# A change to a kernel

A Trainium2 kernel in raw Bass. Each change is traced through the code before it is run; then its result is given, and at the end why.

## The inputs

From the reference program:

~~~python
kernel_name = 'mk_early_fusion_d1_tok_img768_r4_8fd924'
~~~

The reference program's inputs, by name, type and shape:

~~~text
x: float32 [64, 96, 96, 3]
txt: float32 [64, 32, 192]
L0_tok_W: float32 [768, 192]
L0_tok_b: float32 [192]
L0_attn_Wq: float32 [192, 192]
L0_attn_Wk: float32 [192, 192]
L0_attn_Wv: float32 [192, 192]
L0_attn_Wo: float32 [192, 192]
L0_attn_proj: float32 [64, 16]
L0_ffn_in_weight: float32 [768, 192]
L0_ffn_in_bias: float32 [768]
L0_ffn_out_weight: float32 [768, 192]
~~~

## The kernel

This version passes the check below. Parts that the changes do not touch are left out, as marked.

~~~python
from contextlib import ExitStack
import numpy as np
import concourse.bass as bass
from concourse import mybir
from concourse.alu_op_type import AluOpType as ALU
F32 = mybir.dt.float32
F32R = mybir.dt.float32r
ACT = mybir.ActivationFunctionType
AX_X = mybir.AxisListType.X
P = 128
IMAGES, SIDE, CHANNELS, PATCH = 64, 96, 3, 16
GRID = SIDE // PATCH
PATCHES = GRID * GRID
TEXT = 32
SEQ = PATCHES + TEXT
DIM, HEADS = 192, 12
DH = DIM // HEADS
FEAT = 64
PATCH_DIM = PATCH * PATCH * CHANNELS
KC = PATCH_DIM // P
HID = 768
HC = HID // P
LN_EPS = 1e-5
KERNEL_EPS = 1e-4
REST = DIM - P
PAIRS = HEADS // 2
HALF = DIM // 2
VW = DH + 1
QUAD = 32
G = 4
GROUPS = IMAGES // G
GT = G * SEQ
EMB_TILES = IMAGES * PATCHES // P
SUB = 2
LOADS = 3
BODY = SUB * LOADS
ROUNDS = EMB_TILES // BODY
# ... lines 38 to 43 stand in the diff
    return max(value, 0) if isinstance(value, int) else value
class Weights:
    def __init__(self, nc, ctx):
        def sb(name, shape, dt=F32):
            return ctx.enter_context(nc.sbuf_tensor(name, shape, dt))
# ... lines 49 to 55 left out
        self.ident = sb("ident", [P, P])
        self.w1a_hi = sb("w1a_hi", [P, HID], F32R)
        self.w1a_lo = sb("w1a_lo", [P, HID], F32R)
        self.w1b_hi = sb("w1b_hi", [P, HID], F32R)
        self.w1b_lo = sb("w1b_lo", [P, HID], F32R)
        self.w2_parts = sb("w2_parts", [P, HC, 2, DIM], F32R)
        self.b1 = sb("b1_sb", [P, HC])
class Embedding:
    def __init__(self, nc, ctx, raw, acc, x_tiles, tok_w, tok_b, patches):
        def sb(name, shape, dt=F32):
            return ctx.enter_context(nc.sbuf_tensor(name, shape, dt))
        def sem(name):
            return ctx.enter_context(nc.semaphore(name))
        self.nc, self.raw, self.acc = nc, raw, acc
        self.x_tiles, self.tok_w, self.tok_b, self.patches = x_tiles, tok_w, tok_b, patches
        self.w_raw = sb("emb_w_raw", [P, KC, DIM])
        self.w_parts = sb("emb_w_parts", [P, KC, 2, DIM], F32R)
        self.bias = sb("emb_bias", [P, DIM])
        self.x_hi = sb("emb_x_hi", [P, RING, KC, P], F32R)
        self.x_lo = sb("emb_x_lo", [P, RING, KC, P], F32R)
        self.part = sb("emb_part", [P, RING, DIM])
# ... lines 77 to 85 left out
        self.stored = [sem(f"emb_stored{s}") for s in range(RING)]
    def sync_first(self, sp):
        def load(n):
            sp.dma_start(self.raw[n], self.x_tiles[n]).then_inc(self.loaded[n], 16)
# ... lines 90 to 94 left out
    def sync_tile(self, sp, r, u, more=True):
# ... lines 96 to 138 left out
    def tensor_tile(self, pe, r, u):
# ... lines 140 to 142 left out
        for c in range(KC):
# ... lines 144 to 146 left out
            last = self.nc.tensor.matmul(self.acc[s][:, 0:DIM], self.x_lo[:, s, c], self.w_parts[:, c, 0],
                                         start=False, stop=(c == KC - 1), skip_group_check=True)
        last.then_inc(self.mm_done, 1)
    def rounds(self, eng, tile, between=lambda: None):
        for u in range(BODY):
            tile(eng, 0, u)
        between()
# ... lines 154 to 160 stand in the diff
        def ps(name, shape):
            return ctx.enter_context(nc.psum_tensor(name, shape, F32))
        def sem(name):
            return ctx.enter_context(nc.semaphore(name))
        eps_tile = sb("eps_tile", [P, 1])
        pow_tile = sb("pow_tile", [SEQ, G])
        ln_eps = sb("ln_eps", [SEQ, G])
        h_in = sb("h_in", [SEQ, G, DIM])
        bn_st = sb("bn_st", [SEQ, G, 6])
        bn_mv = sb("bn_mv", [SEQ, G, 2])
        var_eps = sb("var_eps", [SEQ, G])
        rstd = sb("rstd", [SEQ, G])
        carrier = sb("carrier", [1, 1])
        xn = sb("xn", [SEQ, G, DIM])
        xt0 = sb("xt0", [P, 2, GT], F32R)
        xt1 = sb("xt1", [P, GT], F32R)
# ... lines 177 to 194 left out
        h_res = sb("h_res", [SEQ, G, DIM])
        h_out = sb("h_out", [SEQ, G, DIM])
        tr = [ps("tr0", [P, 512]), ps("tr1", [P, 512])]
        pj_banks = ps("pj", [P, 2, 512])
        pj = [pj_banks[:, 0], pj_banks[:, 1]]
        wide = ps("wide", [P, 4, 512])
        w0_raw, w1_raw, w1a_raw, w1b_raw = (kp_all[:, b] for b in range(G))
        w2_raw = qp[:].rearrange("p q t -> p (q t)")[:, 0:HC * DIM].rearrange("p (c n) -> p c n", c=HC)
        raw = [sb(f"emb_raw{n}", [P, KC, SUB * P])[:] for n in range(LOADS)]
# ... lines 204 to 207 left out
        const_pool = sem("const_pool")
# ... lines 209 to 213 left out
        ffn_weights = sem("ffn_weights")
        h_loaded = sem("h_loaded")
        stats = sem("stats")
        moments = sem("moments")
        var_ready = sem("var_ready")
        rstd_ready = sem("rstd_ready")
        xn_ready = sem("xn_ready")
        x_transposed = sem("x_transposed")
        xt_hi = sem("xt_hi")
        xt_lo = sem("xt_lo")
# ... lines 224 to 229 left out
        v_ready = sem("v_ready")
# ... lines 231 to 242 left out
        qp_exp = sem("qp_exp")
# ... lines 244 to 254 left out
        ot_lo = sem("ot_lo")
        wo_mm = sem("wo_mm")
# ... lines 257 to 268 stand in the diff
        def pipeline(eng, emit):
            def single(i):
                emit(i, i % 2, [0 <= i + d < GROUPS for d in (-2, -1, 0, 1, 2)])
            for i in range(LOOP_FROM):
                single(i)
# ... lines 274 to 280 stand in the diff
        def _(sp):
            def load_tokens(g, dst, done):
# ... lines 283 to 286 left out
            def load(g):
                sp.wait_ge(xn_ready, since(G * g))
                load_tokens(g, h_in, h_loaded)
# ... lines 290 to 295 stand in the diff
                for j in range(3):
                    for row in (0, 2):
# ... lines 298 to 326 left out
            for s in range(RING):
                sp.wait_ge(e.stored[s], 16 * EMB_TILES // RING)
            load_residual(0)
            def emit(i, par, exists):
# ... lines 331 to 349 stand in the diff
                nc.gpsimd.memset(v_aug[s][:], 1.0).then_inc(const_pool, 1)
            nc.gpsimd.memset(bounds[:], 0.0).then_inc(const_pool, 1)
            nc.gpsimd.memset(context[:], 0.0).then_inc(const_pool, 1)
# ... lines 353 to 388 left out
            def root(g):
                pool.wait_ge(moments, G * (g + 1))
                pool.wait_ge(xn_ready, since(G * g))
# ... lines 392 to 398 stand in the diff
                      (w2_raw, w.w2_parts[:, :, 0], w.w2_parts[:, :, 1]))
            for value, hi, lo in splits:
                chained(ffn_weights, nc.gpsimd.tensor_copy(hi, value))
                chained(ffn_weights, nc.gpsimd.tensor_tensor(lo, value, hi.bitcast(F32), ALU.subtract))
            root(1)
            def emit(i, par, exists):
# ... lines 405 to 410 stand in the diff
                        nc.gpsimd.tensor_tensor(kp[:, b], kp[:, b],
                                                eps_tile[0:SEQ].to_broadcast([SEQ, HEADS * FEAT]),
                                                ALU.add).then_inc(kp23_ready, 1)
                    for p in range(PAIRS):
                        pool.wait_ge(qp_exp, PAIRS * i + p + 1)
# ... lines 416 to 421 stand in the diff
                act.wait_ge(v_mm, since(G * g))
                act.wait_ge(x_transposed, 2 * g + 1)
                nc.scalar.activation(xt0[:, 0], pj[1][:, 0:GT], ACT.Copy).then_inc(xt_hi, 1)
                act.wait_ge(x_transposed, 2 * g + 2)
                nc.scalar.activation(xt1[0:REST], pj[0][0:REST, 0:GT], ACT.Copy).then_inc(xt_hi, 1)
# ... lines 427 to 465 left out
            def output_hi(g):
                act.wait_ge(wo_mm, since(G * g))
                act.wait_ge(o_transposed, 2 * g + 1)
                nc.scalar.activation(ot0[:, 0], pj[1][:, 0:GT], ACT.Copy).then_inc(ot_hi, 1)
                act.wait_ge(o_transposed, 2 * g + 2)
                nc.scalar.activation(ot1[0:REST], pj[0][0:REST, 0:GT], ACT.Copy).then_inc(ot_hi, 1)
            e.rounds(act, e.scalar_tile)
            for u in range(BODY):
                e.scalar_tile(act, ROUNDS - 1, u)
                if u == 2:
                    transposed_hi(0)
# ... lines 477 to 483 stand in the diff
                if prev:
                    copy_context(i - 1, 0)
                if cur:
                    for b in range(G):
# ... lines 488 to 493 stand in the diff
                    qk_parts(i + 1, 1 - par, range(4))
                if cur:
                    exp_k(i)
                    exp_q(i, (0, 1))
                if prev:
                    output_hi(i - 1)
# ... lines 500 to 505 stand in the diff
                dve.wait_ge(h_loaded, 32 * (g + 1))
                for b in range(G):
                    nc.vector.bn_stats(bn_st[:, b], h_in[:, b]).then_inc(stats, 1)
                dve.wait_ge(stats, G * (g + 1))
                nc.vector.memset(carrier[:], 0.0)
                for b in range(G):
                    nc.vector.bn_aggr(bn_mv[:, b], bn_st[:, b]).then_inc(moments, 1)
            def norm(g):
                dve.wait_ge(rstd_ready, g + 1)
                dve.wait_ge(x_transposed, since(2 * g))
                for b in range(G):
                    nc.vector.tensor_scalar(xn[:, b], h_in[:, b], bn_mv[:, b, 0:1], rstd[:, b:b + 1],
                                            ALU.subtract, ALU.mult).then_inc(xn_ready, 1)
            def transposed_lo(g):
                dve.wait_ge(xt_hi, 2 * g + 1)
                nc.vector.tensor_tensor(xt0[:, 1], pj[1][:, 0:GT], xt0[:, 0].bitcast(F32),
                                        ALU.subtract).then_inc(xt_lo, 1)
                dve.wait_ge(xt_hi, 2 * g + 2)
                nc.vector.tensor_tensor(xt1[REST:P], pj[0][0:REST, 0:GT], xt1[0:REST].bitcast(F32),
                                        ALU.subtract).then_inc(xt_lo, 1)
# ... lines 526 to 583 left out
            def output_lo(g):
                dve.wait_ge(wo_mm, since(G * g))
                dve.wait_ge(ot_hi, 2 * g + 1)
                nc.vector.tensor_tensor(ot0[:, 1], pj[1][:, 0:GT], ot0[:, 0].bitcast(F32),
                                        ALU.subtract).then_inc(ot_lo, 1)
# ... lines 589 to 600 stand in the diff
            take_moments(0)
            for u in range(BODY):
# ... lines 603 to 608 left out
                    qk_rests(0, (0, 1))
# ... lines 610 to 632 stand in the diff
                if nxt:
# ... lines 634 to 638 left out
                if nxt2:
# ... lines 640 to 646 stand in the diff
                pe.wait_ge(xn_ready, G * (g + 1))
                pe.wait_ge(v_ready, since(G * g))
                for cols, out in ((slice(0, P), pj[1]), (slice(P, DIM), pj[0][0:REST])):
                    for b in range(G):
                        last = nc.tensor.transpose(out[:, tok(b)], xn[:, b, cols], w.ident[0:SEQ, 0:SEQ])
                    last.then_inc(x_transposed, 1)
# ... lines 653 to 695 left out
            def transpose_o(g):
                pe.wait_ge(attn_ready, G * (g + 1))
                for cols, out in ((slice(0, P), pj[1]), (slice(P, DIM), pj[0][0:REST])):
                    for b in range(G):
                        last = nc.tensor.transpose(out[:, tok(b)], attn[:, b, cols], w.ident[0:SEQ, 0:SEQ])
                    last.then_inc(o_transposed, 1)
# ... lines 702 to 710 left out
            def diag_of(g, par):
                pe.wait_ge(maxed, 8 * g + 7)
                for c in range(4):
                    last = nc.tensor.matmul(wide[c * QUAD:(c + 1) * QUAD, 0, 0:GT], w.diag_w[:], qk_sq[par][:, c],
                                            start=True, stop=(c >= 2), skip_group_check=True)
                last.then_inc(diag_mm, 1)
            def transpose_bounds(g):
                pe.wait_ge(maxed, 8 * g + 8)
                for b in range(G):
                    nc.tensor.matmul(wide[0:2 * QUAD, 0, tok(b)], bounds[:, b, 0:2 * QUAD], w.ident[0:SEQ, 0:SEQ],
                                     start=False, stop=True, skip_group_check=True)
# ... lines 722 to 733 stand in the diff
                    if b == 0:
                        pe.wait_ge(nbk_ready, g + 1)
                    if b == 1:
                        pe.wait_ge(nbq_ready, g + 1)
# ... lines 738 to 744 stand in the diff
                    for a in range(2):
                        nc.tensor.matmul(banks[:, a], nb_k[:, tok(b)],
                                         w.sel[:, a * 3 * P:(a + 1) * 3 * P], start=True, stop=False,
                                         skip_group_check=True)
                        for j in range(3):
                            last = nc.tensor.matmul(banks[:, a, j * P:(j + 1) * P],
# ... lines 751 to 765 left out
            for u in range(BODY):
# ... lines 767 to 771 left out
                    pe.wait_ge(att_weights, 8)
# ... lines 773 to 779 stand in the diff
                    if prev:
# ... lines 781 to 789 stand in the diff
                    pe.wait_ge(stacked, 16 * 9 * (i + 1))
                    if prev2:
                        pe.wait_ge(res_ready, since(G * (i - 1)))
                    elif prev:
                        pe.wait_ge(qp_exp, since(PAIRS * i))
# ... lines 795 to 811 left out
                if cur:
# ... lines 813 to 818 stand in the diff
                if nxt:
# ... lines 820 to 829 left out
                    transpose_o(i - 1)
# ... lines 831 to 1070 stand in the diff
    a = {k: np.asarray(v) for k, v in inputs.items()}
# ... lines 1072 to 1074 left out
        "x_tiles": x,
# ... lines 1076 to 1093 left out
~~~

## The check

Each version is built for the chip and then run in the instruction-level simulator with its race detector on. The run must end, and the outputs must be finite and agree with the reference within bounds. A version can fail by a data race, a semaphore race, a deadlock, NaN or inf, wrong values, a read of memory that it has not written, or a refusal by the build. The simulator fills memory that was never written with NaN and refuses most reads of bytes that still belong to an earlier tile.

## Change 1, to the kernel above

~~~diff
--- before.py
+++ after.py
@@ -38,6 +38,7 @@
 RING = 3
 FT = 256
 F_ITERS = IMAGES * SEQ // FT
+TT = FT // P
 def split_passes(hi0, lo0, hi1, lo1, x_hi0, x_lo0, x_st1):
     return [(hi0, x_hi0), (lo0, x_hi0), (hi0, x_lo0), (hi1, x_st1), (lo1, x_st1[0:REST])]
 def since(value):
@@ -154,7 +155,217 @@
         with eng.Fori(1, ROUNDS - 1) as r:
             for u in range(BODY):
                 tile(eng, r, u)
-def attention_phase(nc, w, x_tiles, tok_w, tok_b, w_all, proj_t, w1_t, b1, w2, txt, patches, mixed):
+class FeedForward:
+    def __init__(self, nc, ctx, w, e, banks, mixed, mixed_stored, out):
+        def sb(name, shape, dt=F32):
+            return ctx.enter_context(nc.sbuf_tensor(name, shape, dt))
+        def sem(name):
+            return ctx.enter_context(nc.semaphore(name))
+        def cut(buffer, *sizes):
+            letters = " ".join("abcd"[:len(buffer.shape) - 1])
+            flat = buffer.rearrange(f"p {letters} -> p ({letters})")
+            ends = np.cumsum(sizes)
+            return [flat[:, int(end - size):int(end)] for size, end in zip(sizes, ends)]
+        def rows(piece):
+            return piece.rearrange("p (b d) -> p b d", b=TT)
+        self.nc, self.w, self.mixed_stored = nc, w, mixed_stored
+        row, wide_row = TT * DIM, HC * FT
+        h_in0, h_in1, xn = cut(e.raw[0], row, row, row)
+        h_res, part, h_out = cut(e.raw[1], row, row, row)
+        hid, = cut(e.raw[2], wide_row)
+        hid_hi, = cut(e.x_hi[:], wide_row)
+        hid_lo, = cut(e.x_lo[:], wide_row)
+        xt00, xt01, xt10, xt11 = cut(e.w_parts[:], 2 * FT, 2 * FT, FT, FT)
+        self.h_in = [rows(h_in0), rows(h_in1)]
+        self.xn = rows(xn)
+        self.xt0 = [x.rearrange("p (k t) -> p k t", k=2) for x in (xt00, xt01)]
+        self.xt1 = [xt10, xt11]
+        self.hid, self.hid_hi, self.hid_lo = (x.rearrange("p (c t) -> p c t", c=HC) for x in (hid, hid_hi, hid_lo))
+        self.h_res, self.part, self.h_out = rows(h_res), rows(part), rows(h_out)
+        self.pow_tile = sb("f_pow", [P, TT])
+        self.ln_eps = sb("f_ln_eps", [P, TT])
+        self.bn_st = sb("f_bn_st", [P, TT, 6])
+        self.bn_mv = [sb(f"f_bn_mv{s}", [P, TT, 2]) for s in range(2)]
+        self.var_eps = sb("f_var_eps", [P, TT])
+        self.rstd = sb("f_rstd", [P, TT])
+        self.carrier = sb("f_carrier", [1, 1])
+        self.tr, self.up, self.down = banks
+        self.const_pool = sem("f_const_pool")
+        self.h_loaded = sem("f_h_loaded")
+        self.stats = sem("f_stats")
+        self.moments = sem("f_moments")
+        self.var_ready = sem("f_var_ready")
+        self.rstd_ready = sem("f_rstd_ready")
+        self.xn_ready = sem("f_xn_ready")
+        self.x_transposed = sem("f_x_transposed")
+        self.xt_hi = sem("f_xt_hi")
+        self.xt_lo = sem("f_xt_lo")
+        self.up_mm = sem("f_up_mm")
+        self.gelu_done = sem("f_gelu_done")
+        self.hid_hi_ready = sem("f_hid_hi_ready")
+        self.hid_lo_ready = sem("f_hid_lo_ready")
+        self.down_mm = sem("f_down_mm")
+        self.res_loaded = sem("f_res_loaded")
+        self.part_ready = sem("f_part_ready")
+        self.res_ready = sem("f_res_ready")
+        self.stored = sem("f_stored")
+        self.rows_in = mixed.flatten_outer_dims()
+        self.rows_out = out.flatten_outer_dims()
+    def rows(self, dram, g):
+        return dram[bass.ds(g * FT, FT), :].rearrange("(a p) d -> p a d", p=P)
+    def pipeline(self, eng, cycle):
+        def single(i):
+            cycle(eng, i, i % 2, [0 <= i + d < F_ITERS for d in (-2, -1, 0, 1, 2)])
+        single(2)
+        with eng.Fori(3, F_ITERS - 3, 2) as i:
+            cycle(eng, i, 1, [True] * 5)
+            cycle(eng, i + 1, 0, [True] * 5)
+        for i in range(F_ITERS - 2, F_ITERS + 2):
+            single(i)
+    def load(self, sp, g, par):
+        if isinstance(g, int) and g < GROUPS:
+            sp.wait_ge(self.mixed_stored, 16 * (g + 1))
+        sp.wait_ge(self.xn_ready, since(TT * g))
+        sp.dma_start(self.h_in[par][:], self.rows(self.rows_in, g)).then_inc(self.h_loaded, 16)
+    def load_residual(self, sp, g):
+        sp.wait_ge(self.part_ready, since(TT * g))
+        sp.dma_start(self.h_res[:], self.rows(self.rows_in, g)).then_inc(self.res_loaded, 16)
+    def root(self, pool, g, par):
+        pool.wait_ge(self.moments, TT * (g + 1))
+        pool.wait_ge(self.xn_ready, since(TT * g))
+        self.nc.gpsimd.tensor_tensor(self.var_eps[:], self.bn_mv[par][:, :, 1], self.ln_eps[:],
+                                     ALU.add).then_inc(self.var_ready, 1)
+        pool.wait_ge(self.var_ready, g + 1)
+        self.nc.gpsimd.tensor_tensor(self.rstd[:], self.var_eps[:], self.pow_tile[:], ALU.pow).then_inc(self.rstd_ready, 1)
+    def transposed_hi(self, act, g, par):
+        act.wait_ge(self.up_mm, since(HC * (g - 1)))
+        act.wait_ge(self.x_transposed, 2 * g + 1)
+        self.nc.scalar.activation(self.xt0[par][:, 0], self.tr[0][:, 0:FT], ACT.Copy).then_inc(self.xt_hi, 1)
+        act.wait_ge(self.x_transposed, 2 * g + 2)
+        self.nc.scalar.activation(self.xt1[par][0:REST], self.tr[1][0:REST, 0:FT], ACT.Copy).then_inc(self.xt_hi, 1)
+    def take_moments(self, dve, g, par):
+        dve.wait_ge(self.h_loaded, 16 * (g + 1))
+        for b in range(TT):
+            self.nc.vector.bn_stats(self.bn_st[:, b], self.h_in[par][:, b]).then_inc(self.stats, 1)
+        dve.wait_ge(self.stats, TT * (g + 1))
+        self.nc.vector.memset(self.carrier[:], 0.0)
+        for b in range(TT):
+            self.nc.vector.bn_aggr(self.bn_mv[par][:, b], self.bn_st[:, b]).then_inc(self.moments, 1)
+    def norm(self, dve, g, par):
+        dve.wait_ge(self.rstd_ready, g + 1)
+        dve.wait_ge(self.x_transposed, since(2 * g))
+        for b in range(TT):
+            self.nc.vector.tensor_scalar(self.xn[:, b], self.h_in[par][:, b], self.bn_mv[par][:, b, 0:1],
+                                         self.rstd[:, b:b + 1], ALU.subtract, ALU.mult).then_inc(self.xn_ready, 1)
+    def transposed_lo(self, dve, g, par):
+        dve.wait_ge(self.xt_hi, 2 * g + 1)
+        self.nc.vector.tensor_tensor(self.xt0[par][:, 1], self.tr[0][:, 0:FT], self.xt0[par][:, 0].bitcast(F32),
+                                ALU.subtract).then_inc(self.xt_lo, 1)
+        dve.wait_ge(self.xt_hi, 2 * g + 2)
+        self.nc.vector.tensor_tensor(self.xt1[par][REST:P], self.tr[1][0:REST, 0:FT], self.xt1[par][0:REST].bitcast(F32),
+                                ALU.subtract).then_inc(self.xt_lo, 1)
+    def residual(self, dve, g, par):
+        dve.wait_ge(self.res_loaded, 16 * (g + 1))
+        dve.wait_ge(self.res_ready, since(TT * g))
+        dve.wait_ge(self.down_mm, HC * (g + 1))
+        for b in range(TT):
+            self.nc.vector.tensor_tensor(self.part[:, b], self.down[par][b][:, DIM:2 * DIM], self.h_res[:, b],
+                                    ALU.add).then_inc(self.part_ready, 1)
+        dve.wait_ge(self.part_ready, TT * (g + 1))
+        dve.wait_ge(self.stored, since(16 * g))
+        for b in range(TT):
+            self.nc.vector.tensor_tensor(self.h_out[:, b], self.down[par][b][:, 0:DIM], self.part[:, b],
+                                    ALU.add).then_inc(self.res_ready, 1)
+    def transpose_x(self, pe, g):
+        pe.wait_ge(self.xn_ready, TT * (g + 1))
+        pe.wait_ge(self.xt_lo, since(2 * g))
+        for cols, bank in ((slice(0, P), self.tr[0]), (slice(P, DIM), self.tr[1][0:REST])):
+            for b in range(TT):
+                last = self.nc.tensor.transpose(bank[:, b * P:(b + 1) * P], self.xn[:, b, cols], self.w.ident[:])
+            last.then_inc(self.x_transposed, 1)
+    def up_chunk(self, pe, g, par, c):
+        if c == 0:
+            pe.wait_ge(self.xt_lo, 2 * (g + 1))
+        pe.wait_ge(self.gelu_done, since(HC * g + c - 1))
+        pe.wait_ge(self.hid_hi_ready, since(HC * g + c - 1))
+        s = slice(c * P, (c + 1) * P)
+        ps5 = split_passes(self.w.w1a_hi[:, s], self.w.w1a_lo[:, s], self.w.w1b_hi[:, s], self.w.w1b_lo[0:REST, s],
+                           self.xt0[par][:, 0], self.xt0[par][:, 1], self.xt1[par][:])
+        for n, (wt, x) in enumerate(ps5):
+            last = self.nc.tensor.matmul(self.up[c % 2][:, 0:FT], wt, x, start=(n == 0), stop=(n == 4))
+        last.then_inc(self.up_mm, 1)
+    def down_chunk(self, pe, g, par, c):
+        if c == 0:
+            pe.wait_ge(self.res_ready, since(TT * (g - 1)))
+        pe.wait_ge(self.hid_lo_ready, HC * g + c + 1)
+        for b in range(TT):
+            t = slice(b * P, (b + 1) * P)
+            self.nc.tensor.matmul(self.down[par][b][:, 0:2 * DIM], self.hid_hi[:, c, t],
+                             self.w.w2_parts[:, c].rearrange("p k n -> p (k n)"),
+                             start=(c == 0), stop=False, skip_group_check=True)
+            last = self.nc.tensor.matmul(self.down[par][b][:, 0:DIM], self.hid_lo[:, c, t], self.w.w2_parts[:, c, 0],
+                                    start=False, stop=(c == HC - 1), skip_group_check=True)
+        last.then_inc(self.down_mm, 1)
+    def gelu(self, act, g, c, prev):
+        bank = self.up[c % 2][:, 0:FT]
+        act.wait_ge(self.up_mm, HC * g + c + 1)
+        if prev:
+            act.wait_ge(self.hid_lo_ready, HC * (g - 1) + c + 1)
+        self.nc.scalar.activation(self.hid[:, c], bank, ACT.Gelu, bias=self.w.b1[:, c:c + 1]
+                                  ).then_inc(self.gelu_done, 1)
+        if prev:
+            act.wait_ge(self.down_mm, HC * (g - 1) + c + 1)
+        self.nc.scalar.activation(self.hid_hi[:, c], bank, ACT.Gelu, bias=self.w.b1[:, c:c + 1]
+                                  ).then_inc(self.hid_hi_ready, 1)
+    def hidden_lo(self, dve, g, c, prev):
+        dve.wait_ge(self.hid_hi_ready, HC * g + c + 1)
+        if prev:
+            dve.wait_ge(self.down_mm, HC * (g - 1) + c + 1)
+        self.nc.vector.tensor_tensor(self.hid_lo[:, c], self.hid[:, c], self.hid_hi[:, c].bitcast(F32),
+                                     ALU.subtract).then_inc(self.hid_lo_ready, 1)
+    def sync_cycle(self, sp, i, par, exists):
+        prev2, prev, cur, nxt, nxt2 = exists
+        if nxt2:
+            self.load(sp, i + 2, par)
+        if prev:
+            self.load_residual(sp, i - 1)
+        if prev2:
+            sp.wait_ge(self.res_ready, TT * (i - 1))
+            sp.dma_start(self.rows(self.rows_out, i - 2), self.h_out[:]).then_inc(self.stored, 16)
+    def gpsimd_cycle(self, pool, i, par, exists):
+        prev2, prev, cur, nxt, nxt2 = exists
+        if nxt2:
+            self.root(pool, i + 2, par)
+    def scalar_cycle(self, act, i, par, exists):
+        prev2, prev, cur, nxt, nxt2 = exists
+        if cur:
+            for c in range(HC):
+                self.gelu(act, i, c, prev)
+                if c == 2 and nxt:
+                    self.transposed_hi(act, i + 1, 1 - par)
+    def vector_cycle(self, dve, i, par, exists):
+        prev2, prev, cur, nxt, nxt2 = exists
+        if nxt:
+            self.norm(dve, i + 1, 1 - par)
+        if prev2:
+            self.residual(dve, i - 2, par)
+        if cur:
+            for c in range(HC):
+                self.hidden_lo(dve, i, c, prev)
+                if c == 2 and nxt:
+                    self.transposed_lo(dve, i + 1, 1 - par)
+                if c == 3 and nxt2:
+                    self.take_moments(dve, i + 2, par)
+    def tensor_cycle(self, pe, i, par, exists):
+        prev2, prev, cur, nxt, nxt2 = exists
+        for c in range(HC):
+            if cur:
+                self.up_chunk(pe, i, par, c)
+            if prev:
+                self.down_chunk(pe, i - 1, 1 - par, c)
+            if c == 2 and nxt:
+                self.transpose_x(pe, i + 1)
+def all_phases(nc, w, x_tiles, tok_w, tok_b, w_all, proj_t, w1_t, b1, w2, txt, patches, mixed, out):
     with ExitStack() as ctx:
         def sb(name, shape, dt=F32):
             return ctx.enter_context(nc.sbuf_tensor(name, shape, dt))
@@ -257,12 +468,16 @@
         res_loaded = sem("res_loaded")
         res_ready = sem("res_ready")
         h_stored = sem("h_stored")
+        f = FeedForward(nc, ctx, w, e, (pj, [wide[:, 0], wide[:, 1]], [tr, [wide[:, 2], wide[:, 3]]]),
+                        mixed, h_stored, out)
         block = ctx.enter_context(nc.Block())
         def tok(b):
             return slice(b * SEQ, (b + 1) * SEQ)
         def passes(c0, c1, x0, x1, t):
             return split_passes(w.w0_hi[:, c0:c1], w.w0_lo[:, c0:c1], w.w1_hi[:, c0:c1], w.w1_lo[0:REST, c0:c1],
                                 x0[:, 0, t], x0[:, 1, t], x1[:, t])
+        OUTPUT_BANKS = (2, 3, 0, 1)
+        LAST_OUTPUT_BANKS = (2, 3, 2, 3)
         def feature_banks(b):
             return (wide[0:SEQ, 2:4], wide[0:SEQ, 0:2], pj_banks[0:SEQ], wide[0:SEQ, 2:4])[b][:, :, 0:3 * P]
         LOOP_FROM, LOOP_TO = 3, GROUPS - 3
@@ -274,7 +489,7 @@
             with eng.Fori(LOOP_FROM, LOOP_TO - 1, 2) as i:
                 emit(i, LOOP_FROM % 2, [True] * 5)
                 emit(i + 1, (LOOP_FROM + 1) % 2, [True] * 5)
-            for i in range(LOOP_TO, GROUPS + 2):
+            for i in range(LOOP_TO, GROUPS):
                 single(i)
         patch_rows = patches.rearrange("(b n) d -> b n d", n=PATCHES)
         @block.sync
@@ -290,6 +505,9 @@
             def load_residual(g):
                 sp.wait_ge(res_ready, since(G * g))
                 load_tokens(g, h_res, res_loaded)
+            def store(g):
+                sp.wait_ge(res_ready, G * (g + 1))
+                sp.dma_start(mixed[bass.ds(g * G, G)].rearrange("b s d -> s b d"), h_out[:]).then_inc(h_stored, 16)
             def stack_up(g, par):
                 sp.wait_ge(fq_mm, since(PAIRS * (g - 1)))
                 sp.wait_ge(qk_hi_ready, 4 * (g + 1))
@@ -331,19 +549,29 @@
                 prev2, prev, cur, nxt, nxt2 = exists
                 if nxt2:
                     load(i + 2)
+                elif nxt:
+                    f.load(sp, 0, 0)
                 if prev2:
-                    sp.wait_ge(res_ready, since(G * (i - 1)))
-                    sp.dma_start(mixed[bass.ds((i - 2) * G, G)].rearrange("b s d -> s b d"), h_out[:]
-                                 ).then_inc(h_stored, 16)
-                    if prev:
-                        load_residual(i - 1)
+                    store(i - 2)
+                    load_residual(i - 1)
                 if nxt:
                     stack_up(i + 1, 1 - par)
             pipeline(sp, emit)
+            f.load(sp, 1, 1)
+            f.load_residual(sp, 0)
+            store(GROUPS - 2)
+            load_residual(GROUPS - 1)
+            f.load(sp, 2, 0)
+            f.load(sp, 3, 1)
+            store(GROUPS - 1)
             sp.wait_ge(h_stored, 16 * GROUPS)
+            f.pipeline(sp, f.sync_cycle)
+            sp.wait_ge(f.stored, 16 * F_ITERS)
         @block.gpsimd
         def _(pool):
             nc.gpsimd.memset(pow_tile[:], -0.5).then_inc(const_pool, 1)
+            nc.gpsimd.memset(f.pow_tile[:], -0.5).then_inc(const_pool, 1)
+            nc.gpsimd.memset(f.ln_eps[:], LN_EPS).then_inc(const_pool, 1)
             nc.gpsimd.memset(ln_eps[:], LN_EPS).then_inc(const_pool, 1)
             nc.gpsimd.memset(eps_tile[:], KERNEL_EPS).then_inc(const_pool, 1)
             for s in range(2):
@@ -392,7 +620,7 @@
                 nc.gpsimd.tensor_tensor(var_eps[:], bn_mv[:, :, 1], ln_eps[:], ALU.add).then_inc(var_ready, 1)
                 pool.wait_ge(var_ready, g + 1)
                 nc.gpsimd.tensor_tensor(rstd[:], var_eps[:], pow_tile[:], ALU.pow).then_inc(rstd_ready, 1)
-            pool.wait_ge(const_pool, 7)
+            pool.wait_ge(const_pool, 9)
             root(0)
             pool.wait_ge(ffn_raw_in, 16 * 5)
             splits = ((w1a_raw, w.w1a_hi[:], w.w1a_lo[:]), (w1b_raw, w.w1b_hi[:], w.w1b_lo[:]),
@@ -405,6 +633,8 @@
                 prev2, prev, cur, nxt, nxt2 = exists
                 if nxt2:
                     root(i + 2)
+                elif not nxt:
+                    f.root(pool, 0, 0)
                 if cur:
                     for b in (2, 3):
                         pool.wait_ge(kp_exp, G * i + b + 1)
@@ -416,6 +646,9 @@
                         nc.gpsimd.tensor_tensor(qp[:, p], qp[:, p], eps_tile[:].to_broadcast([P, GT]),
                                                 ALU.add).then_inc(qp_ready, 1)
             pipeline(pool, emit)
+            for g in (1, 2, 3):
+                f.root(pool, g, g % 2)
+            f.pipeline(pool, f.gpsimd_cycle)
         @block.scalar
         def _(act):
             def transposed_hi(g):
@@ -477,7 +710,7 @@
                 if u == 4:
                     qk_parts(0, 0, (0, 1))
             qk_parts(0, 0, (2, 3))
-            act.wait_ge(const_pool, 7)
+            act.wait_ge(const_pool, 9)
             act.wait_ge(ffn_weights, 6)
             def emit(i, par, exists):
                 prev2, prev, cur, nxt, nxt2 = exists
@@ -488,6 +721,8 @@
                         copy_values(i, par, b)
                 if nxt:
                     transposed_hi(i + 1)
+                elif cur:
+                    f.transposed_hi(act, 0, 0)
                 if prev:
                     copy_context(i - 1, 1)
                 if nxt:
@@ -500,6 +735,22 @@
                 if cur:
                     exp_q(i, (2, 3, 4, 5))
             pipeline(act, emit)
+            g = GROUPS - 1
+            f.gelu(act, 0, 0, False)
+            copy_context(g, 0)
+            f.gelu(act, 0, 1, False)
+            f.gelu(act, 0, 2, False)
+            copy_context(g, 1)
+            f.gelu(act, 0, 3, False)
+            f.transposed_hi(act, 1, 1)
+            f.gelu(act, 0, 4, False)
+            f.gelu(act, 0, 5, False)
+            output_hi(g)
+            for c in range(HC):
+                f.gelu(act, 1, c, True)
+                if c == 3:
+                    f.transposed_hi(act, 2, 0)
+            f.pipeline(act, f.scalar_cycle)
         @block.vector
         def _(dve):
             def take_moments(g):
@@ -589,12 +840,12 @@
                 dve.wait_ge(ot_hi, 2 * g + 2)
                 nc.vector.tensor_tensor(ot1[REST:P], pj[0][0:REST, 0:GT], ot1[0:REST].bitcast(F32),
                                         ALU.subtract).then_inc(ot_lo, 1)
-            def residual(g):
+            def residual(g, banks):
                 dve.wait_ge(res_loaded, 32 * (g + 1))
                 dve.wait_ge(h_stored, since(16 * g))
                 for b in range(G):
                     dve.wait_ge(wo_mm, G * g + b + 1)
-                    nc.vector.tensor_tensor(h_out[:, b], wide[0:SEQ, (b + 2) % 4, 0:DIM], h_res[:, b],
+                    nc.vector.tensor_tensor(h_out[:, b], wide[0:SEQ, banks[b], 0:DIM], h_res[:, b],
                                             ALU.add).then_inc(res_ready, 1)
             e.vector_first(dve)
             e.rounds(dve, e.vector_tile)
@@ -610,23 +861,29 @@
             qk_rests(0, (2, 3))
             e.vector_finish(dve, ROUNDS - 1, BODY - 1)
             take_moments(1)
-            dve.wait_ge(const_pool, 7)
+            dve.wait_ge(const_pool, 9)
             def emit(i, par, exists):
                 prev2, prev, cur, nxt, nxt2 = exists
                 if nxt:
                     norm(i + 1)
+                elif cur:
+                    f.take_moments(dve, 0, 0)
                 if prev2:
-                    residual(i - 2)
+                    residual(i - 2, OUTPUT_BANKS)
                 if cur:
                     maxima(i, 0)
                     maxima(i, 1)
                     maxima(i, 2)
                 if nxt:
                     transposed_lo(i + 1)
+                elif cur:
+                    f.norm(dve, 0, 0)
                 if cur:
                     maxima(i, 3)
                 if nxt:
                     qk_rests(i + 1, (0, 1))
+                elif cur:
+                    f.transposed_lo(dve, 0, 0)
                 if cur:
                     bound_of_k(i)
                     bound_of_q(i)
@@ -640,7 +897,30 @@
                     take_moments(i + 2)
                 if prev:
                     output_lo(i - 1)
+                if not nxt:
+                    f.take_moments(dve, 1, 1)
             pipeline(dve, emit)
+            g = GROUPS - 1
+            f.norm(dve, 1, 1)
+            f.hidden_lo(dve, 0, 0, False)
+            residual(g - 1, LAST_OUTPUT_BANKS)
+            for c in (1, 2, 3):
+                f.hidden_lo(dve, 0, c, False)
+            f.transposed_lo(dve, 1, 1)
+            f.take_moments(dve, 2, 0)
+            divide(g)
+            f.hidden_lo(dve, 0, 4, False)
+            f.hidden_lo(dve, 0, 5, False)
+            output_lo(g)
+            f.norm(dve, 2, 0)
+            for c in range(HC):
+                f.hidden_lo(dve, 1, c, True)
+                if c == 1:
+                    residual(g, LAST_OUTPUT_BANKS)
+                if c == 3:
+                    f.transposed_lo(dve, 2, 0)
+                    f.take_moments(dve, 3, 1)
+            f.pipeline(dve, f.vector_cycle)
         @block.tensor
         def _(pe):
             def transpose_x(g):
@@ -722,12 +1002,12 @@
                     last = nc.tensor.matmul(wide[2 * QUAD:P, 1, tok(b)], bounds[:, b, 2 * QUAD:P],
                                             w.ident[0:SEQ, 0:SEQ], start=True, stop=True)
                 last.then_inc(bounds_tr, 1)
-            def output(g, b):
+            def output(g, b, bank):
                 if b == 0:
                     pe.wait_ge(ot_lo, 2 * (g + 1))
                 ps5 = passes(3 * DIM, 4 * DIM, ot0, ot1, tok(b))
                 for n, (wt, x) in enumerate(ps5):
-                    last = nc.tensor.matmul(wide[0:SEQ, (b + 2) % 4, 0:DIM], x, wt, start=(n == 0), stop=(n == 4))
+                    last = nc.tensor.matmul(wide[0:SEQ, bank, 0:DIM], x, wt, start=(n == 0), stop=(n == 4))
                 last.then_inc(wo_mm, 1)
             def features_k(g, par, nxt):
                 for b in range(G):
@@ -738,7 +1018,7 @@
                     if b == 2 and nxt:
                         pe.wait_ge(qk_lo_ready, 4 * (g + 2))
                     if b == 2 and not nxt:
-                        pe.wait_ge(v_ready, G * (g + 1))
+                        pe.wait_ge(f.xt_lo, 2)
                     if b == 3:
                         pe.wait_ge(kp_exp, G * g + 1)
                     banks = feature_banks(b)
@@ -773,7 +1053,7 @@
                 if 2 <= u <= 4:
                     project_qk(0, ((0, 1), (2,), (3,))[u - 2])
             pe.wait_ge(e.out_done, EMB_TILES)
-            pe.wait_ge(const_pool, 7)
+            pe.wait_ge(const_pool, 9)
             def emit(i, par, exists):
                 prev2, prev, cur, nxt, nxt2 = exists
                 for n in range(2):
@@ -781,9 +1061,8 @@
                         context_of(i - 1, 1 - par, n)
                     if prev2:
                         for b in (2 * n, 2 * n + 1):
-                            if prev:
-                                pe.wait_ge(qp_exp, since(PAIRS * (i - 1) + b + 3))
-                            output(i - 2, b)
+                            pe.wait_ge(qp_exp, since(PAIRS * (i - 1) + b + 3))
+                            output(i - 2, b, OUTPUT_BANKS[b])
                 if cur:
                     values(i, 0)
                     values(i, 1)
@@ -813,6 +1092,9 @@
                     dash(i, par, 3)
                 if nxt:
                     project_qk(i + 1, (0, 1))
+                elif cur:
+                    pe.wait_ge(v_ready, G * GROUPS)
+                    f.transpose_x(pe, 0)
                 if cur:
                     diag_of(i, par)
                     transpose_bounds(i)
@@ -831,240 +1113,49 @@
                 if cur:
                     features_q(i, par, (2, 3, 4, 5))
             pipeline(pe, emit)
-def ffn_phase(nc, w, mixed, out):
-    TT = FT // P
-    with ExitStack() as ctx:
-        def sb(name, shape, dt=F32):
-            return ctx.enter_context(nc.sbuf_tensor(name, shape, dt))
-        def ps(name, shape):
-            return ctx.enter_context(nc.psum_tensor(name, shape, F32))
-        def sem(name):
-            return ctx.enter_context(nc.semaphore(name))
-        pow_tile = sb("f_pow", [P, TT])
-        ln_eps = sb("f_ln_eps", [P, TT])
-        h_in = [sb(f"f_h_in{s}", [P, TT, DIM]) for s in range(2)]
-        bn_st = sb("f_bn_st", [P, TT, 6])
-        bn_mv = [sb(f"f_bn_mv{s}", [P, TT, 2]) for s in range(2)]
-        var_eps = sb("f_var_eps", [P, TT])
-        rstd = sb("f_rstd", [P, TT])
-        carrier = sb("f_carrier", [1, 1])
-        xn = sb("f_xn", [P, TT, DIM])
-        xt0 = [sb(f"f_xt0_{s}", [P, 2, FT], F32R) for s in range(2)]
-        xt1 = [sb(f"f_xt1_{s}", [P, FT], F32R) for s in range(2)]
-        hid = sb("f_hid", [P, HC, FT])
-        hid_hi = sb("f_hid_hi", [P, HC, FT], F32R)
-        hid_lo = sb("f_hid_lo", [P, HC, FT], F32R)
-        h_res = sb("f_h_res", [P, TT, DIM])
-        part = sb("f_part", [P, TT, DIM])
-        h_out = sb("f_h_out", [P, TT, DIM])
-        tr = [ps("f_tr0", [P, 512]), ps("f_tr1", [P, 512])]
-        up = [ps("f_up0", [P, 512]), ps("f_up1", [P, 512])]
-        down = [[ps(f"f_down{s}{b}", [P, 512]) for b in range(TT)] for s in range(2)]
-        const_pool = sem("f_const_pool")
-        h_loaded = sem("f_h_loaded")
-        stats = sem("f_stats")
-        moments = sem("f_moments")
-        var_ready = sem("f_var_ready")
-        rstd_ready = sem("f_rstd_ready")
-        xn_ready = sem("f_xn_ready")
-        x_transposed = sem("f_x_transposed")
-        xt_hi = sem("f_xt_hi")
-        xt_lo = sem("f_xt_lo")
-        up_mm = sem("f_up_mm")
-        gelu_done = sem("f_gelu_done")
-        hid_hi_ready = sem("f_hid_hi_ready")
-        hid_lo_ready = sem("f_hid_lo_ready")
-        down_mm = sem("f_down_mm")
-        res_loaded = sem("f_res_loaded")
-        part_ready = sem("f_part_ready")
-        res_ready = sem("f_res_ready")
-        stored = sem("f_stored")
-        block = ctx.enter_context(nc.Block())
-        rows_in = mixed.flatten_outer_dims()
-        rows_out = out.flatten_outer_dims()
-        def tile_rows(rows, g):
-            return rows[bass.ds(g * FT, FT), :].rearrange("(a p) d -> p a d", p=P)
-        LOOP_FROM, LOOP_TO = 3, F_ITERS - 2
-        def pipeline(eng, emit):
-            def single(i):
-                emit(i, i % 2, [0 <= i + d < F_ITERS for d in (-2, -1, 0, 1, 2)])
-            for i in range(LOOP_FROM):
-                single(i)
-            with eng.Fori(LOOP_FROM, LOOP_TO - 1, 2) as i:
-                emit(i, LOOP_FROM % 2, [True] * 5)
-                emit(i + 1, (LOOP_FROM + 1) % 2, [True] * 5)
-            for i in range(LOOP_TO, F_ITERS + 2):
-                single(i)
-        @block.sync
-        def _(sp):
-            def load(g, par):
-                sp.wait_ge(xn_ready, since(TT * g))
-                sp.dma_start(h_in[par][:], tile_rows(rows_in, g)).then_inc(h_loaded, 16)
-            def load_residual(g):
-                sp.wait_ge(part_ready, since(TT * g))
-                sp.dma_start(h_res[:], tile_rows(rows_in, g)).then_inc(res_loaded, 16)
-            load(0, 0)
-            load(1, 1)
-            load_residual(0)
-            def emit(i, par, exists):
-                prev2, prev, cur, nxt, nxt2 = exists
-                if nxt2:
-                    load(i + 2, par)
-                if prev2:
-                    if prev:
-                        load_residual(i - 1)
-                    sp.wait_ge(res_ready, since(TT * (i - 1)))
-                    sp.dma_start(tile_rows(rows_out, i - 2), h_out[:]).then_inc(stored, 16)
-            pipeline(sp, emit)
-            sp.wait_ge(stored, 16 * F_ITERS)
-        @block.gpsimd
-        def _(pool):
-            nc.gpsimd.memset(pow_tile[:], -0.5).then_inc(const_pool, 1)
-            nc.gpsimd.memset(ln_eps[:], LN_EPS).then_inc(const_pool, 1)
-            pool.wait_ge(const_pool, 2)
-            def root(g, par):
-                pool.wait_ge(moments, TT * (g + 1))
-                pool.wait_ge(xn_ready, since(TT * g))
-                nc.gpsimd.tensor_tensor(var_eps[:], bn_mv[par][:, :, 1], ln_eps[:], ALU.add).then_inc(var_ready, 1)
-                pool.wait_ge(var_ready, g + 1)
-                nc.gpsimd.tensor_tensor(rstd[:], var_eps[:], pow_tile[:], ALU.pow).then_inc(rstd_ready, 1)
-            root(0, 0)
-            root(1, 1)
-            def emit(i, par, exists):
-                prev2, prev, cur, nxt, nxt2 = exists
-                if nxt2:
-                    root(i + 2, par)
-            pipeline(pool, emit)
-        @block.scalar
-        def _(act):
-            def transposed_hi(g, par):
-                act.wait_ge(up_mm, since(HC * (g - 1)))
-                act.wait_ge(x_transposed, 2 * g + 1)
-                nc.scalar.activation(xt0[par][:, 0], tr[0][:, 0:FT], ACT.Copy).then_inc(xt_hi, 1)
-                act.wait_ge(x_transposed, 2 * g + 2)
-                nc.scalar.activation(xt1[par][0:REST], tr[1][0:REST, 0:FT], ACT.Copy).then_inc(xt_hi, 1)
-            transposed_hi(0, 0)
-            def emit(i, par, exists):
-                prev2, prev, cur, nxt, nxt2 = exists
-                if not cur:
-                    return
-                for c in range(HC):
-                    act.wait_ge(up_mm, HC * i + c + 1)
-                    act.wait_ge(hid_lo_ready, since(HC * (i - 1) + c + 1 if prev else 0))
-                    nc.scalar.activation(hid[:, c], up[c % 2][:, 0:FT], ACT.Gelu,
-                                         bias=w.b1[:, c:c + 1]).then_inc(gelu_done, 1)
-                    act.wait_ge(down_mm, since(HC * (i - 1) + c + 1 if prev else 0))
-                    nc.scalar.activation(hid_hi[:, c], up[c % 2][:, 0:FT], ACT.Gelu,
-                                         bias=w.b1[:, c:c + 1]).then_inc(hid_hi_ready, 1)
-                    if c == 2 and nxt:
-                        transposed_hi(i + 1, 1 - par)
-            pipeline(act, emit)
-        @block.vector
-        def _(dve):
-            def take_moments(g, par):
-                dve.wait_ge(h_loaded, 16 * (g + 1))
-                for b in range(TT):
-                    nc.vector.bn_stats(bn_st[:, b], h_in[par][:, b]).then_inc(stats, 1)
-                dve.wait_ge(stats, TT * (g + 1))
-                nc.vector.memset(carrier[:], 0.0)
-                for b in range(TT):
-                    nc.vector.bn_aggr(bn_mv[par][:, b], bn_st[:, b]).then_inc(moments, 1)
-            def norm(g, par):
-                dve.wait_ge(rstd_ready, g + 1)
-                dve.wait_ge(x_transposed, since(2 * g))
-                for b in range(TT):
-                    nc.vector.tensor_scalar(xn[:, b], h_in[par][:, b], bn_mv[par][:, b, 0:1], rstd[:, b:b + 1],
-                                            ALU.subtract, ALU.mult).then_inc(xn_ready, 1)
-            def transposed_lo(g, par):
-                dve.wait_ge(xt_hi, 2 * g + 1)
-                nc.vector.tensor_tensor(xt0[par][:, 1], tr[0][:, 0:FT], xt0[par][:, 0].bitcast(F32),
-                                        ALU.subtract).then_inc(xt_lo, 1)
-                dve.wait_ge(xt_hi, 2 * g + 2)
-                nc.vector.tensor_tensor(xt1[par][REST:P], tr[1][0:REST, 0:FT], xt1[par][0:REST].bitcast(F32),
-                                        ALU.subtract).then_inc(xt_lo, 1)
-            def residual(g, par):
-                dve.wait_ge(res_loaded, 16 * (g + 1))
-                dve.wait_ge(res_ready, since(TT * g))
-                dve.wait_ge(down_mm, HC * (g + 1))
-                for b in range(TT):
-                    nc.vector.tensor_tensor(part[:, b], down[par][b][:, DIM:2 * DIM], h_res[:, b],
-                                            ALU.add).then_inc(part_ready, 1)
-                dve.wait_ge(part_ready, TT * (g + 1))
-                dve.wait_ge(stored, since(16 * g))
-                for b in range(TT):
-                    nc.vector.tensor_tensor(h_out[:, b], down[par][b][:, 0:DIM], part[:, b],
-                                            ALU.add).then_inc(res_ready, 1)
-            take_moments(0, 0)
-            norm(0, 0)
-            take_moments(1, 1)
-            transposed_lo(0, 0)
-            def emit(i, par, exists):
-                prev2, prev, cur, nxt, nxt2 = exists
-                if nxt:
-                    norm(i + 1, 1 - par)
-                if prev2:
-                    residual(i - 2, par)
-                if cur:
-                    for c in range(HC):
-                        dve.wait_ge(hid_hi_ready, HC * i + c + 1)
-                        dve.wait_ge(down_mm, since(HC * (i - 1) + c + 1 if prev else 0))
-                        nc.vector.tensor_tensor(hid_lo[:, c], hid[:, c], hid_hi[:, c].bitcast(F32),
-                                                ALU.subtract).then_inc(hid_lo_ready, 1)
-                        if c == 2 and nxt:
-                            transposed_lo(i + 1, 1 - par)
-                        if c == 3 and nxt2:
-                            take_moments(i + 2, par)
-            pipeline(dve, emit)
-        @block.tensor
-        def _(pe):
-            def transpose_x(g):
-                pe.wait_ge(xn_ready, TT * (g + 1))
-                pe.wait_ge(xt_lo, since(2 * g))
-                for cols, bank in ((slice(0, P), tr[0]), (slice(P, DIM), tr[1][0:REST])):
-                    for b in range(TT):
-                        last = nc.tensor.transpose(bank[:, b * P:(b + 1) * P], xn[:, b, cols], w.ident[:])
-                    last.then_inc(x_transposed, 1)
-            def up_chunk(g, par, c):
-                if c == 0:
-                    pe.wait_ge(xt_lo, 2 * (g + 1))
-                pe.wait_ge(gelu_done, since(HC * g + c - 1))
-                pe.wait_ge(hid_hi_ready, since(HC * g + c - 1))
-                s = slice(c * P, (c + 1) * P)
-                ps5 = split_passes(w.w1a_hi[:, s], w.w1a_lo[:, s], w.w1b_hi[:, s], w.w1b_lo[0:REST, s],
-                                   xt0[par][:, 0], xt0[par][:, 1], xt1[par][:])
-                for n, (wt, x) in enumerate(ps5):
-                    last = nc.tensor.matmul(up[c % 2][:, 0:FT], wt, x, start=(n == 0), stop=(n == 4))
-                last.then_inc(up_mm, 1)
-            def down_chunk(g, par, c):
-                if c == 0:
-                    pe.wait_ge(res_ready, since(TT * (g - 1)))
-                pe.wait_ge(hid_lo_ready, HC * g + c + 1)
-                for b in range(TT):
-                    t = slice(b * P, (b + 1) * P)
-                    nc.tensor.matmul(down[par][b][:, 0:2 * DIM], hid_hi[:, c, t],
-                                     w.w2_parts[:, c].rearrange("p k n -> p (k n)"),
-                                     start=(c == 0), stop=False, skip_group_check=True)
-                    last = nc.tensor.matmul(down[par][b][:, 0:DIM], hid_lo[:, c, t], w.w2_parts[:, c, 0],
-                                            start=False, stop=(c == HC - 1), skip_group_check=True)
-                last.then_inc(down_mm, 1)
-            transpose_x(0)
-            def emit(i, par, exists):
-                prev2, prev, cur, nxt, nxt2 = exists
-                for c in range(HC):
-                    if cur:
-                        up_chunk(i, par, c)
-                    if prev:
-                        down_chunk(i - 1, 1 - par, c)
-                    if c == 2 and nxt:
-                        transpose_x(i + 1)
-            pipeline(pe, emit)
+            g, par = GROUPS - 1, (GROUPS - 1) % 2
+            pe.wait_ge(ffn_weights, 6)
+            pe.wait_ge(qp_exp, PAIRS * GROUPS)
+            f.up_chunk(pe, 0, 0, 0)
+            context_of(g, par, 0)
+            f.up_chunk(pe, 0, 0, 1)
+            output(g - 1, 0, 2)
+            output(g - 1, 1, 3)
+            context_of(g, par, 1)
+            f.up_chunk(pe, 0, 0, 2)
+            for b in (2, 3):
+                pe.wait_ge(res_ready, G * (g - 1) + b - 1)
+                output(g - 1, b, b)
+            context_of(g, par, 2)
+            f.up_chunk(pe, 0, 0, 3)
+            context_of(g, par, 3)
+            pe.wait_ge(ot_lo, 2 * g)
+            f.transpose_x(pe, 1)
+            for b in range(G):
+                attend(g, b)
+            f.up_chunk(pe, 0, 0, 4)
+            f.up_chunk(pe, 0, 0, 5)
+            pe.wait_ge(f.xt_lo, 4)
+            transpose_o(g)
+            for c in range(HC):
+                f.up_chunk(pe, 1, 1, c)
+                f.down_chunk(pe, 0, 0, c)
+                if c == 1:
+                    for b in range(G):
+                        if b < 2:
+                            pe.wait_ge(res_ready, G * (g - 1) + b + 3)
+                        else:
+                            pe.wait_ge(res_ready, G * g + b - 1)
+                        output(g, b, 2 + b % 2)
+                if c == 3:
+                    f.transpose_x(pe, 2)
+            f.pipeline(pe, f.tensor_cycle)
 def build_program(nc, x_tiles, txt, tok_w, tok_b, w_all, proj_t, w1_t, b1, w2, out):
     patches = nc.dram_tensor("patches", (IMAGES * PATCHES, DIM), F32, kind="Internal").ap()
     mixed = nc.dram_tensor("mixed", (IMAGES, SEQ, DIM), F32, kind="Internal").ap()
     with ExitStack() as ctx:
         w = Weights(nc, ctx)
-        attention_phase(nc, w, x_tiles, tok_w, tok_b, w_all, proj_t, w1_t, b1, w2, txt, patches, mixed)
-        ffn_phase(nc, w, mixed, out)
+        all_phases(nc, w, x_tiles, tok_w, tok_b, w_all, proj_t, w1_t, b1, w2, txt, patches, mixed, out)
 def kernel(**inputs):
     import concourse.bacc as bacc
     from concourse.bass_utils import run_bass_kernel_spmd
~~~

### Trace

1. Inventory, in diff order.
- `TT` = 2.
- `FeedForward` cuts its tiles from `e.raw`, `e.x_hi`, `e.x_lo`, `e.w_parts`. It adds nine small tiles and 19 semaphores.
- `f` takes banks `pj` (transposes), `wide` 0/1 (up), `tr` (down, parity 0) and `wide` 2/3 (down, parity 1).
- The attention pipeline stops at i = 15.
- SP, Pool, ACT, DVE and PE each get a hand-written tail, then `f.pipeline`.
- `const_pool` goes from 7 to 9.
- `output` and `residual` take bank arguments. The `features_k` wait for b == 2 becomes `f.xt_lo, 2`.
- `ffn_phase` and its block go.

2. Sizes. `e.raw[n]` has 6*256 = 1536 elements; three rows of 2*192 = 384 make 1152, and `wide_row` = 6*256 = 1536 fits exactly. `x_hi` and `x_lo` have 3*6*128 = 2304, enough for 1536. `w_parts` has 6*2*192 = 2304, and the cuts take 512+512+256+256 = 1536. The rounded operands (`hid_hi`, `hid_lo`, `xt0`, `xt1`) lie in F32R tensors; `hid` and the `h_*` tiles in F32. PSUM is 2+2+4 = 8 banks, and the old FFN PSUM is gone. SBUF growth is a few hundred bytes at most.

3. Constants. Memsets are `pow_tile`, two for `f`, `ln_eps`, `eps_tile`, two `v_aug`, `bounds`, `context`: nine, matching the wait. `f.const_pool` is never used, and Pool's own wait for 9 covers `f.root`.

4. Loop bounds. `GROUPS` = 16, `F_ITERS` = 64*68/256 = 17. Attention has 0..2, the loop 3..12, then 13..15. FFN has 2, the loop `Fori(3, 14, 2)` covering 3..14, then 15..18. Tiles 0 and 1 are in the tails. Loads reach 4..16 in cycles 2..14, and residual loads 1..16 in cycles 2..17. The counts close.

5. DRAM `mixed`. Could an FFN load read rows not stored? Tile g ends at row 256(g+1) and group g at 272(g+1), so `mixed_stored, 16*(g+1)` suffices. Only one store is in flight, since `residual(g)` waits `h_stored` 16*g. SP waits 256 before `f.pipeline`.

6. SP against DVE. SP issues `f.load(2)` (f.xn_ready 4), `f.load(3)` (6), then `store(15)`. DVE runs `f.norm(1)`, `residual(14)`, `take_moments(2)`, `divide(15)`, `f.norm(2)`, then `residual(15)` after `hidden_lo(1,1)`. `store(14)` needs only `residual(14)`, and `load_residual(15)` needs res_ready 60. Load 2 needs norm 1, and load 3 needs norm 2, which precedes `residual(15)`. No cycle.

7. Group 15 on the front side. DVE: moments 0, `residual(13)`, maxima 0..2, `f.norm(0)`, maxima 3, `f.transposed_lo(0)`. Pool begins cycle 15 with `f.root(0)`, needing moments 2. PE waits v_ready 64 and then transposes into `pj`. ACT copies those banks. `features_k` b = 2 reuses `pj` after f.xt_lo 2, which follows both readers.
ACT places `f.transposed_hi(0)` before `copy_context(14, 1)`. Might PE need that context copy before `f.transpose_x(0)`? PE's `attend(i - 1)` in the normal cycle is in left-out lines, so this ordering is not decided by the print. In the printed tail `attend` follows all four contexts, which fits a late place.

8. PE tail up to `attend`. `qp_exp` 96 frees the feature banks. `up_chunk` 0 and 1 write `wide` 0 and 1. `output(14)` b = 0,1 goes to banks 2,3. b = 2,3 waits res_ready 57 and 58, exactly the first two reads of `residual(14)`, whose banks are (2,3,2,3). Chunk 2 waits gelu_done and hid_hi_ready 1. `f.transpose_x(1)` waits ot_lo 30, so `output_lo(14)`, and `output_hi(14)` before it, have left `pj`.

9. ACT tail. gelu 0, context copy 0, gelu 1, gelu 2, context copy 1, gelu 3, `f.transposed_hi(1)`. PE supplies up_mm 3 before context 2, and up_mm 4 before context 3, needing gelu_done 2 and hid_hi_ready 2. Both context copies can complete before `attend`. Chunks 4 and 5 need gelu_done 3 and 4, supplied by gelu 2 and 3. `transpose_o(15)` waits f.xt_lo 4 and attn_ready 64. `divide(15)` stands after `take_moments(2)`, and load 2 follows `residual(14)` only. No cycle.

10. The c loop. `up_chunk(1,1,0)` waits gelu_done 5 and hid_hi_ready 5, so chunk 4 has been read from `wide` 0. `down_chunk(0)` writes `tr` after attn_ready 64; the printed lines show nothing that reads `tr` in the tail after `divide`. At c = 1, `output(15)` waits res_ready 59, 60, 61, 62: reads of banks 2,3,2,3 in turn. `hidden_lo(1,1)` needs down_mm 2, issued before those outputs, so `residual(15)` is reached. `transpose_x(2)` at c = 3 follows ot_lo 32, which frees `pj`, and xn_ready 6.

11. Most exposed handover: `down_chunk(1, 1, 0)` in cycle 2 writes `wide` 2/3, and its `res_ready` wait is `since(0)`. `residual(15)` reads b = 2,3 from those banks at res_ready 63 and 64, which PE never awaits. Is it ordered? Before it PE runs `up_chunk(2, 0, 0)` with `wait_ge(self.xt_lo, 6)`. `transposed_lo(2)` raises that on DVE at c = 3, after `residual(15)` at c = 1. The Trainium skill's TensorE page states the DVE queue is strict FIFO. The order holds.

12. Reused SBUF. `h_in[0]` is rewritten by load 2 after xn_ready 4. `xt0[0]` is rewritten by `transposed_hi(2)` after up_mm 6. `hid` and `hid_hi` for g = 1 wait hid_lo_ready and down_mm. `f.load(0)` overwrites `e.raw[0]` after SP waited for all embedding stores. `hid_hi` over `e.x_hi` follows PE's later increments.

13. FFN weights. The old block barrier is gone; PE waits `ffn_weights, 6` and ACT too. `w.b1` has its DMA in left-out lines. Pool's `ffn_raw_in, 16 * 5` could cover it, then ffn_weights carries the order. The print does not decide this.

14. Steady FFN cycles. Cycle 2: norm(3) needs root(3), moments 8, given by `take_moments(3)` in the tail. `residual(0)` needs down_mm 6. `down_chunk(2)` in cycle 3 waits res_ready 2. At i = 18 only `residual(16)` and its store remain, and SP ends at 16*17. The counts agree.

15. Weighing. No printed line shows a fault. The riskiest new access is the write of `wide` 2/3 in step 11, closed by `self.xt_lo, 2 * (g + 1)` at g = 2. Remaining doubt sits in the unseen place of `attend` (deadlock) and the unseen load of `b1` (race). The forecast is a pass.

Verdict before the run: it passes the check (chance of passing: 76 in 100).

### Result

The version passed the check.

## Why change 1 passed

A near version deadlocked:

~~~text
DeadlockException: Deadlock detected!
simulate(): machine quiescent with 47 timeline(s) still parked — deadlock:
  core 0 I-1432: parked on SemWait { wait: SyncWait { sync_type: semaphore, id: 134, ant_name: Some("v_mm"), wait_mode: sem_ge_imm, wait_value: Some(63), wait_reg: None }, receive_overhead_ns: 8 }
  core 0 I-2742: parked on SemWait { wait: SyncWait { sync_type: semaphore, id: 166, ant_name: Some("f_h_loaded"), wait_mode: sem_ge_imm, wait_value: Some(16), wait_reg: None }, receive_overhead_ns: 7 }
[cut]
~~~

From that version to this one:

~~~diff
--- before.py
+++ after.py
@@ -550,4 +550,6 @@
                 if nxt2:
                     load(i + 2)
+                elif nxt:
+                    f.load(sp, 0, 0)
                 if prev2:
                     store(i - 2)
@@ -556,5 +558,4 @@
                     stack_up(i + 1, 1 - par)
             pipeline(sp, emit)
-            f.load(sp, 0, 0)
             f.load(sp, 1, 1)
             f.load_residual(sp, 0)
@@ -882,4 +883,6 @@
                 if nxt:
                     qk_rests(i + 1, (0, 1))
+                elif cur:
+                    f.transposed_lo(dve, 0, 0)
                 if cur:
                     bound_of_k(i)
@@ -896,5 +899,4 @@
                     output_lo(i - 1)
                 if not nxt:
-                    f.transposed_lo(dve, 0, 0)
                     f.take_moments(dve, 1, 1)
             pipeline(dve, emit)
~~~

The tight place is the handover in attention cycles 14 and 15. In cycle 15, DVE runs `f.take_moments(dve, 0, 0)` before `residual(i - 2, OUTPUT_BANKS)`. It therefore waits for `f.h_loaded` 16 before it can raise `res_ready` from 52 to 56 for group 13. SP in that cycle runs `store(i - 2)`, which waits for `res_ready` 56. The load must be issued before that store. The line `elif nxt: f.load(sp, 0, 0)` does this: it fires at i = 14, the only cycle with `nxt` true and `nxt2` false. Its own wait, `h_stored` 16, asks only for the store of group 0.

The near version issued the load after `pipeline(sp, emit)`. SP then parked in `store(13)` and DVE on the load behind it. The message shows one side, `f_h_loaded` with wait_value 16. The `v_mm` wait at 63 = 4*15 + 3 is likely ACT's copy of group 15's values for b = 2, starved downstream because PE needs banks that `residual(13)` has not read. SP's own entry is not in the printed part, so that side comes from the code. The repair also moves `f.transposed_lo(dve, 0, 0)` ahead of `output_lo(14)`. The `f_h_loaded` message does not test that move, but it likely removes a second cycle: PE's `features_k(15)` waits for `f.xt_lo` 2 at b == 2, `output_lo(14)` waits for ACT's `output_hi(14)`, and ACT runs that after `exp_k(15)`, whose waits are in left-out lines. The rule is in the code: each queue issues in its order, so a wait may not stand ahead of work that its producer's queue awaits before it issues that producer.

On a chip. No chip run of this version is shown, and a pass in the simulator leaves that open.

The trace in hindsight. The forecast was right, but no step tested the placement that mattered. Step 7 lists "moments 0, `residual(13)`" without asking when SP loads tile 0, and step 6 starts its cycle check at `f.load(2)`. Step 7 also lists `f.transposed_lo(0)` after maxima 3 without asking whether it must stand before `output_lo(14)`.

Step 1, "nine small tiles": there are eight, counting `f_bn_mv` twice. Step 9, "load 2 follows `residual(14)` only": it also waits `f.xn_ready` 4, that is `f.norm(1)`, which DVE runs earlier, so the conclusion stands.

Steps 7 and 13 rest on left-out lines. The pass settles both in the simulator: the place of `attend` made no deadlock and the load of `b1` no race. Step 11's order, through `f.xt_lo` 6, recounts correctly.

To carry over. When a second phase's first tile is moved into the last cycles of a first phase, check for each early wait that its producer is issued ahead of any wait in that queue which needs the waiting engine's later work.
